# A change to a kernel

A Trainium2 kernel in raw Bass. Each change is traced through the code before it is run; then its result is given, and at the end why.

## The inputs

From the reference program:

~~~python
kernel_name = 'mk_seq_preln_d1_jaxref_r4_15a2a5'
~~~

The reference program's inputs, by name, type and shape:

~~~text
L0_attn_hidden_states: float32 [4, 1024, 512]
L0_attn_Wq: float32 [512, 2048]
L0_attn_Wk: float32 [512, 2048]
L0_attn_Wv: float32 [512, 2048]
L0_attn_conv_q: float32 [2048, 4]
L0_attn_conv_k: float32 [2048, 4]
L0_attn_conv_v: float32 [2048, 4]
L0_attn_Wf1: float32 [512, 128]
L0_attn_Wf2: float32 [128, 128]
L0_attn_Wb: float32 [512, 16]
L0_attn_A_log: float32 [16]
L0_attn_dt_bias: float32 [128]
L0_attn_Wg: float32 [512, 2048]
L0_attn_bg: float32 [2048]
L0_attn_norm_w: float32 [128]
L0_attn_Wo: float32 [2048, 512]
L0_ffn_gate_W: float32 [6, 512]
L0_ffn_W1: float32 [6, 512, 352]
L0_ffn_b1: float32 [6, 352]
L0_ffn_W2: float32 [6, 352, 512]
L0_ffn_b2: float32 [6, 512]
~~~

## The kernel

This version passes the check below. Parts that the changes do not touch are left out, as marked.

~~~python
from contextlib import ExitStack
import concourse.bass as bass
from concourse import mybir
P = 128
F32 = mybir.dt.float32
F32R = mybir.dt.float32r
I32 = mybir.dt.int32
U32 = mybir.dt.uint32
ALU = mybir.AluOpType
ACT = mybir.ActivationFunctionType
AX_X = mybir.AxisListType.X
class Step:
    def __init__(self, odd, z=None, par_z=None, z_first=False, a=None, par_a=None, m=None, par_m=None, jm=None,
                 m_first=False, b=None, par_b=None, jb=None, c=None, ends=False, e=None, he=None, je=None):
        self.odd = odd
        self.z, self.par_z, self.z_first = z, par_z, z_first
        self.a, self.par_a = a, par_a
        self.m, self.par_m, self.jm, self.m_first = m, par_m, jm, m_first
        self.b, self.par_b, self.jb = b, par_b, jb
        self.c, self.ends = c, ends
        self.e, self.he, self.je = e, he, je
class Signal:
    def __init__(self, sem, per):
        self.sem, self.per = sem, per
    def at(self, unit, k):
        return unit * self.per + k
def wait_apart(eng, sem, value, passed):
    eng.wait_ge(sem, value)
    eng.sem_inc(passed, 1)
def preln_delta_moe(nc, x, Wq, Wk, Wv, conv_q, conv_k, conv_v, Wf1, Wf2, Wb, A_log, dt_bias, Wg, bg,
                    norm_w, Wo, gate_W, W1, b1, W2, b2, out):
    B, T, D = x.shape
    H = A_log.shape[0]
    HC = Wq.shape[1]
    NG = Wf2.shape[1] // H
    GG = P // NG
    KC = D // P
    J = T // P
    UC = B * P
    TAPS = conv_q.shape[1]
    HALO = TAPS - 1
    LEVELS = 7
    SCALE = float(P) ** -0.5
    L2_EPS, LN_EPS = 1e-6, 1e-5
    E, _, FF = W1.shape
    FCH = [(0, 128), (128, 128), (256, FF - 256)]
    NF = len(FCH)
    assert HC == H * P and UC == 512 and H * NG == P and H % 2 == 0 and J % 2 == 0 and J > 2 and 256 < FF <= 384
    GRAIN = 2.0 ** 46
    assert 1 << LEVELS == P
    PRODUCTS = [(2 * UC - (2 * UC >> l), UC >> l) for l in range(LEVELS + 1)]
    PC = PRODUCTS[-1][0] + PRODUCTS[-1][1]
    y_scratch = nc.dram_tensor("y_scratch", [J, B, P, H, P], F32, kind="Internal").ap()
    beta_scratch = nc.dram_tensor("beta_scratch", [H, J, UC], F32, kind="Internal").ap()
    decay_scratch = nc.dram_tensor("decay_scratch", [H, NG, J, PC], F32, kind="Internal").ap()
    with ExitStack() as whole:
        bank = [whole.enter_context(nc.psum_tensor(f"bank{i}", [P, 512], F32)) for i in range(8)]
        ident = whole.enter_context(nc.sbuf_tensor("ident", [P, P], F32))
        ones = whole.enter_context(nc.sbuf_tensor("ones", [P, P], F32))
        ln_eps = whole.enter_context(nc.sbuf_tensor("ln_eps", [P, 1], F32))
# ... lines 61 to 64 left out
def attention(nc, ctx, env):
# ... lines 66 to 68 left out
    (B, T, D, H, NG, GG, KC, J, UC, TAPS, HALO, LEVELS, SCALE, L2_EPS, LN_EPS, GRAIN, PRODUCTS, PC) = (env[n] for n in (
        "B", "T", "D", "H", "NG", "GG", "KC", "J", "UC", "TAPS", "HALO", "LEVELS", "SCALE", "L2_EPS", "LN_EPS", "GRAIN",
        "PRODUCTS", "PC"))
    y_scratch, beta_scratch, decay_scratch = env["y_scratch"], env["beta_scratch"], env["decay_scratch"]
    bank, ident, ones, ln_eps = env["bank"], env["ident"], env["ones"], env["ln_eps"]
    def sb(name, shape, dt=F32):
        return ctx.enter_context(nc.sbuf_tensor(name, shape, dt))
    def sem(name):
        return ctx.enter_context(nc.semaphore(name))
    def signal(name, per):
        return Signal(sem(name), per)
    xT = sb("xT", [P, KC, J * UC])
    mean_ones = sb("mean_ones", [P, P])
    level_mask = sb("level_mask", [P, LEVELS, UC // 2])
    pairs = sb("pairs", [P, LEVELS, UC], F32R)
    all_pairs = sb("all_pairs", [P, 2, UC])
    state = sb("state", [P, UC])
    ident_r = sb("ident_r", [P, P], F32R)
    ones_r = sb("ones_r", [P, P], F32R)
    ident_each = sb("ident_each", [P, UC])
    ZI = sb("ZI", [P, LEVELS - 1, UC], F32R)
    norm_w_col = sb("norm_w_col", [P, 1])
    l2_eps = sb("l2_eps", [P, 1])
    with ExitStack() as c0:
        def sb0(name, shape, dt=F32):
            return c0.enter_context(nc.sbuf_tensor(name, shape, dt))
        def sem0(name):
            return c0.enter_context(nc.semaphore(name))
# ... lines 97 to 141 left out
        NCONST = 5 + NG
        ATANH = [2.0 / n for n in range(1, 16, 2)]
        SP_STEPS = 4 + len(ATANH)
# ... lines 145 to 158 left out
            def store(j):
                sp.wait_ge(beta_steps, j * 2 + 2)
                sp.dma_start(beta_scratch[:, bass.ds(j, 1), :].rearrange("h a c -> h (a c)"),
                             b_out[:]).then_inc(scratch_stored, 16)
                sp.wait_ge(products_ready, j * LEVELS + LEVELS)
                sp.dma_start(decay_scratch.rearrange("h g j c -> (h g) j c")[:, bass.ds(j, 1), :]
                             .rearrange("h a c -> h (a c)"), decay[:]).then_inc(scratch_stored, 16)
# ... lines 166 to 176 left out
        def _(pool):
# ... lines 178 to 185 left out
            nc.gpsimd.memset(level_mask[:], GRAIN).then_inc(pool_steps, 1)
            nc.gpsimd.memset(all_pairs[:, 1], 0.0)
            nc.gpsimd.memset(state[:], 0.0)
            pool.wait_ge(pool_steps, 3)
# ... lines 190 to 192 left out
            nc.gpsimd.tensor_copy(ident_each[:].rearrange("p (b t) -> p b t", b=B), each)
            nc.gpsimd.tensor_scalar(all_pairs[:, 0].rearrange("p (b t) -> p b t", b=B), each, -1.0, None, ALU.mult)
            for l in range(LEVELS - 1):
                nc.gpsimd.tensor_copy(ZI[:, l].rearrange("p (b t) -> p b t", b=B), each)
            for l in range(LEVELS):
                nc.gpsimd.tensor_scalar(pairs[:, l].rearrange("p (b t) -> p b t", b=B), each, 0.0, None, ALU.mult)
            for l in range(LEVELS):
                half, blocks = 1 << l, P >> (l + 1)
# ... lines 201 to 208 left out
            with pool.Fori(0, J) as j:
                pool.wait_ge(decay_ready, j + 1)
                for l in range(LEVELS):
                    if l > 0:
                        pool.wait_ge(products_ready, j * LEVELS + l)
                    (at, n), (to, _) = PRODUCTS[l:l + 2]
                    pair = decay[:, at:at + n].rearrange("p (m two) -> p m two", two=2)
                    nc.gpsimd.tensor_tensor(decay[:, to:to + n // 2], pair[:, :, 0], pair[:, :, 1],
                                            ALU.mult).then_inc(products_ready, 1)
# ... lines 218 to 244 left out
                def chained(k, ins):
                    ins.then_inc(sp_vec_steps, 1)
                    dve.wait_ge(sp_vec_steps, n + k)
# ... lines 248 to 268 left out
        def _(act):
# ... lines 270 to 274 left out
            def inverse_std(j):
                act.wait_ge(ln_steps, j * 4 + 2)
                nc.scalar.activation(log_var[:], mv[:, :, 1], ACT.Ln, bias=ln_eps[:, 0:1]).then_inc(ln_steps, 1)
                act.wait_ge(ln_steps, j * 4 + 3)
                nc.scalar.activation(rstd[:], log_var[:], ACT.Exp, scale=-0.5).then_inc(ln_steps, 1)
            def chunk(j, first):
                for k in range(KC):
                    act.wait_ge(x_transposed, j * KC + (k + 1))
                    nc.scalar.activation(xT[:, k, bass.ds(j * UC, UC)], bank[k][:], ACT.Copy).then_inc(xT_ready, 1)
                act.wait_ge(beta_logits_done, j + 1)
                if not first:
                    act.wait_ge(beta_steps, j * 2 - 1)
                nc.scalar.activation(b_exp[:], bank[5][0:H, :], ACT.Exp, scale=-1.0).then_inc(beta_exp_ready, 1)
                act.wait_ge(f1_done, j + 1)
                nc.scalar.activation(f1_sb[:], bank[4][:], ACT.Copy).then_inc(f1_ready, 1)
                if not first:
                    decays(j - 1)
# ... lines 292 to 297 left out
            def decays(j):
                act.wait_ge(softplus_ready, j + 1)
                act.wait_ge(scratch_stored, j * 32 + 32)
                nc.scalar.activation(decay[:, 0:UC], softplus[:], ACT.Exp, scale=rate_col[:, 0:1]).then_inc(decay_ready, 1)
# ... lines 302 to 348 left out
    KQ = sb("KQ", [P, 2, UC])
    KQ_scan = sb("KQ_scan", [P, 2, UC])
    KR = sb("KR", [P, UC])
    X = [sb(f"X{p}", [P, UC], F32R) for p in range(2)]
# ... lines 353 to 364 left out
    HEAD_LOADS = 8
    REFINEMENTS = 2
# ... lines 367 to 370 left out
    qk_projected = signal("qk_projected", 2)
    v_projected = signal("v_projected", 1)
    gate_projected = signal("gate_projected", 1)
    sums_done = signal("sums_done", 2)
    diag_done = signal("diag_done", 1)
    level_done = signal("level_done", LEVELS)
    z_done = signal("z_done", LEVELS - 1)
    x_done = signal("x_done", LEVELS - 1)
    t_done = signal("t_done", LEVELS - 1)
    k_transposed = signal("k_transposed", 1)
    u_done = signal("u_done", 1)
    product_done = signal("product_done", REFINEMENTS)
    correction_done = signal("correction_done", REFINEMENTS)
    o_state_done = signal("o_state_done", 1)
    delta_done = signal("delta_done", 1)
    o_done = signal("o_done", 1)
    s_done = signal("s_done", 1)
    y_sums_done = signal("y_sums_done", 1)
    qk_halo_ready, v_halo_ready = signal("qk_halo_ready", 1), signal("v_halo_ready", 1)
    qk_conv_steps, v_conv_steps = signal("qk_conv_steps", 2 * (TAPS - 1)), signal("v_conv_steps", TAPS - 1)
    qk_first_tap, v_first_tap = signal("qk_first_tap", 2), signal("v_first_tap", 1)
    state_ready = signal("state_ready", 1)
    chunk_decay_ready = signal("chunk_decay_ready", 1)
    residual_ready = signal("residual_ready", REFINEMENTS)
    delta_refined = signal("delta_refined", REFINEMENTS)
    hats_ready = signal("hats_ready", 1)
    unit_ready = signal("unit_ready", 1)
    scaled = signal("scaled", LEVELS)
    pairs_ready = signal("pairs_ready", LEVELS + 1)
    t1_ready = signal("t1_ready", 1)
    x1_ready = signal("x1_ready", 1)
    zi_ready = signal("zi_ready", LEVELS - 1)
    yg_ready = signal("yg_ready", 1)
    y_ready = signal("y_ready", 1)
    qk_pre_ready, v_pre_ready = signal("qk_pre_ready", 2), signal("v_pre_ready", 1)
    scan_ready = signal("scan_ready", 1)
    pairs_kept = signal("pairs_kept", 1)
    silu_ready = signal("silu_ready", 2)
    squares_ready = signal("squares_ready", 2)
    v_silu_ready = signal("v_silu_ready", 1)
    sums_taken = signal("sums_taken", 2)
    rnorm_ready = signal("rnorm_ready", 2)
    y_sums_free = sem("y_sums_free")
    y_rn_ready = signal("y_rn_ready", 1)
    gate_ready = signal("gate_ready", 1)
    x_ready = signal("x_ready", LEVELS - 1)
    t_ready = signal("t_ready", LEVELS - 2)
    k_rows_ready = signal("k_rows_ready", 1)
    u_ready = signal("u_ready", 1)
    u_kept = signal("u_kept", 1)
    delta_ready = signal("delta_ready", 1)
    y_sq_ready = signal("y_sq_ready", 1)
    square_ready = signal("square_ready", 2)
    squares_rest_ready = signal("squares_rest_ready", 2)
    keys_scaled = signal("keys_scaled", LEVELS)
    def wait(eng, sig, unit, k):
        eng.wait_ge(sig.sem, sig.at(unit, k))
    def cols(b):
        return slice(b * P, (b + 1) * P)
    def half_cols(b):
        return slice(b * (P // 2), (b + 1) * (P // 2))
    def halves(ap, l, which):
        if len(ap.shape) == 2:
            return ap.rearrange("p (m two s) -> p m two s", two=2, s=1 << l)[:, :, which, :]
        return ap.rearrange("p k (m two s) -> p k m two s", two=2, s=1 << l)[:, :, :, which, :]
    def products(odd, l):
        at, n = PRODUCTS[l]
        return decay_u[odd][:, at:at + n]
    def by_batch(ap):
        return ap.rearrange("p (b t) -> p b t", b=B)
    def on_each_batch(ap):
        return ap.unsqueeze(1).to_broadcast([P, B, P])
# ... lines 443 to 461 left out
    def _(sp):
        def load_head(h, par):
            at = bass.ds(h * P, P)
            for m, W in enumerate((Wq, Wk, Wv, Wg)):
                sp.dma_start(weights[par][:, m, :, :], W.rearrange("(k p) n -> p k n", p=P)[:, :, at]) \
                    .then_inc(head_loaded, 16)
            for m, c in enumerate((conv_q, conv_k, conv_v)):
                sp.dma_start(taps[par][:, m, :], c[at, :]).then_inc(head_loaded, 16)
            sp.dma_start(bg_col[par][:], bg.rearrange("(c o) -> c o", o=1)[at, :]).then_inc(head_loaded, 16)
        def load_unit(h, j, odd):
            sp.dma_start(beta_u[:], beta_scratch[bass.ds(h, 1), bass.ds(j, 1), :].rearrange("a b c -> (a b) c")
                         .to_broadcast([P, UC])).then_inc(unit_loaded.sem, 16)
            rows = decay_scratch[bass.ds(h, 1), :, bass.ds(j, 1), :].rearrange("a g b c -> (a g) (b c)")
            sp.dma_start(decay_u[odd][:], rows.unsqueeze(1).to_broadcast([NG, GG, PC])).then_inc(unit_loaded.sem, 16)
        def load_next(h, par):
            wait(sp, gate_ready, h * J - 1, 1)
            wait(sp, v_conv_steps, h * J - 1, TAPS - 1)
            load_head(h + 1, 1 - par)
# ... lines 480 to 493 left out
    def _(pe):
        def step(s):
# ... lines 496 to 514 left out
                    elif w == 2:
                        if a is not None:
                            wait(pe, qk_pre_ready, a, 1)
                        else:
                            wait(pe, v_pre_ready, b, 1)
                    elif a is not None:
                        wait(pe, qk_pre_ready, a, 2)
                    else:
                        wait(pe, gate_ready, c, 1)
                for k in ks:
                    last = nc.tensor.matmul(bank[w % 2][:], weights[par][:, w, k, :],
                                            xT[:, k, u % J * UC:(u % J + 1) * UC], start=k == 0, stop=k == KC - 1)
                if ks[-1] == KC - 1:
                    last.then_inc(done.sem, 1)
            def diagonal():
                if m is None:
                    return
                wait(pe, unit_ready, m, 1)
                if b is not None:
                    wait(pe, k_rows_ready, b, 1)
                for i in range(B):
                    last = nc.tensor.matmul(bank[4][:, cols(i)], KR[:, cols(i)], q_hat[:, cols(i)], start=True, stop=True)
                last.then_inc(diag_done.sem, 1)
            def level(l):
                if m is None:
                    return
                if l == 0:
                    wait(pe, unit_ready, m, 1)
                else:
                    wait(pe, scaled, m, l)
                    wait(pe, keys_scaled, m, l)
                    wait(pe, pairs_ready, m, l)
                to = bank[3 + l % 2][:].rearrange("p (k b m s) -> p k b m s", k=2, b=B, s=1 << l)
                for i in range(B):
                    last = nc.tensor.matmul(to[:, :, i], KR[:, cols(i)], halves(KQ[:, :, cols(i)], l, 1),
                                            start=True, stop=True)
                last.then_inc(level_done.sem, 1)
            def transpose_pairs():
                if m is None:
                    return
                wait(pe, pairs_ready, m, 2)
                if b is not None:
                    wait(pe, x_ready, b, LEVELS - 1)
                for i in range(B):
                    last = nc.tensor.matmul(bank[5][:, cols(i)], pairs[:, 0, cols(i)], ident_r[:], start=True, stop=True)
                last.then_inc(t_done.sem, 1)
            def inverse_z(l):
                if b is None:
                    return
                if l == 1:
                    wait(pe, t1_ready, b, 1)
                else:
                    wait(pe, t_ready, b, l - 1)
                for i in range(B):
                    last = nc.tensor.matmul(bank[5][:, half_cols(i)], pairs[:, l, cols(i)], halves(T_inv[:, cols(i)], l, 0),
                                            start=True, stop=True)
                last.then_inc(z_done.sem, 1)
            def inverse_xt(l):
                if b is None:
# ... lines 574 to 605 left out
            def apply_inverse(u, to):
                for i in range(B):
                    last = nc.tensor.matmul(bank[7][:, cols(i)], X[u % 2][:, cols(i)], to[:, cols(i)], start=True, stop=True)
                return last
# ... lines 610 to 622 left out
            def output_of_state():
                if b is None:
                    return
                if c is not None:
                    wait(pe, yg_ready, c, 1)
                for i in range(B):
                    last = nc.tensor.matmul(bank[6][:, cols(i)], state[:, cols(i)], KQ_scan[:, 1, cols(i)], start=i == 0,
                                            stop=False, skip_group_check=True)
                last.then_inc(o_state_done.sem, 1)
            def first_delta():
                if b is None:
                    return
                wait(pe, x_ready, b, LEVELS - 1)
                wait(pe, u_ready, b, 1)
                wait(pe, u_kept, b, 1)
                apply_inverse(b, U_r).then_inc(delta_done.sem, 1)
            def refine(u, n):
                if u is None:
                    return
                if n == 0:
                    wait(pe, pairs_kept, u, 1)
                    wait(pe, delta_ready, u, 1)
                else:
                    wait(pe, delta_refined, u, n)
                for i in range(B):
                    last = nc.tensor.matmul(bank[7][:, cols(i)], pairs_scan[u % 2][:, 0, cols(i)], delta[:, cols(i)],
                                            start=True, stop=True)
                last.then_inc(product_done.sem, 1)
            def correct_by_residual(n):
                if c is None:
                    return
                wait(pe, residual_ready, c, n + 1)
                apply_inverse(c, residual).then_inc(correction_done.sem, 1)
            def output():
                if c is None:
                    return
                wait(pe, delta_refined, c, REFINEMENTS)
                for i in range(B):
                    last = nc.tensor.matmul(bank[6][:, cols(i)], delta[:, cols(i)], pairs_scan[c % 2][:, 1, cols(i)],
                                            start=False, stop=i == B - 1, skip_group_check=True)
                last.then_inc(o_done.sem, 1)
            def next_state():
                if c is None:
                    return
                for i in range(B):
                    last = nc.tensor.matmul(bank[7][:, cols(i)], k_rows[c % 2][:, cols(i)], delta[:, cols(i)], start=True,
                                            stop=True)
                last.then_inc(s_done.sem, 1)
            def transpose_keys():
                if m is None:
                    return
                wait(pe, keys_scaled, m, LEVELS)
                wait(pe, pairs_ready, m, LEVELS)
                for i in range(B):
                    last = nc.tensor.transpose(bank[4][:, cols(i)], KR[:, cols(i)], ident[:])
                last.then_inc(k_transposed.sem, 1)
            def y_sums():
                if c is None:
                    return
                if a is not None:
                    wait(pe, sums_taken, a, 2)
                wait(pe, y_sq_ready, c, 1)
                nc.tensor.matmul(bank[2][:], mean_ones[:], y_sq[:], start=True, stop=True).then_inc(y_sums_done.sem, 1)
            correct_by_residual(0)
            project(2, (0, 1))
            inverse_z(1)
            project(2, (2,))
            diagonal()
            level(0)
            inverse_xt(1)
            refine(c, 1)
            project(2, (3,))
            inverse_z(2)
            level(1)
            project(3, (0,))
            inverse_xt(2)
            correct_by_residual(1)
            project(3, (1,))
            inverse_z(3)
            project(3, (2,))
            level(2)
# ... lines 704 to 736 left out
    def _(dve):
        dve.sem_inc(state_ready.sem, 1)
        def step(s):
            z, a, m, b, c, e = s.z, s.a, s.m, s.b, s.c, s.e
            def halo(u, first, before, steps, per, rows, ready):
                if u is None:
                    return
                if before is not None:
                    wait(dve, steps, before, per)
                if first:
                    nc.vector.memset(pre[:, rows, :, 0:HALO], 0.0).then_inc(ready.sem, 1)
                else:
                    nc.vector.tensor_copy(pre[:, rows, :, 0:HALO], pre[:, rows, :, P:P + HALO]).then_inc(ready.sem, 1)
            def convolve(w, which=range(1, TAPS)):
                u, par = (a, s.par_a) if w < 2 else (m, s.par_m)
                if u is None:
                    return
                steps, n = (qk_conv_steps, w * (TAPS - 1)) if w < 2 else (v_conv_steps, 0)
                for t in which:
                    if t == 1:
                        wait(dve, qk_first_tap if w < 2 else v_first_tap, u, w + 1 if w < 2 else 1)
                    else:
                        wait(dve, steps, u, n + t - 1)
                    nc.vector.scalar_tensor_tensor(conv[:, w], pre[:, w, :, t:t + P], taps[par][:, w, t:t + 1], conv[:, w],
                                                   ALU.mult, ALU.add).then_inc(steps.sem, 1)
            def scale(l):
                if m is None:
                    return
                wait(dve, level_done, m, l + 1)
                if l == 0:
                    wait(dve, unit_ready, m, 1)
                else:
                    wait(dve, scaled, m, l)
                blocks = UC >> (l + 1)
                pair = products(1 - s.odd, l).rearrange("p (m two) -> p m two", two=2)
                second_halves = halves(KQ[:], l, 1)
                nc.vector.tensor_tensor(second_halves, second_halves,
                                        pair[:, :, 0:1].unsqueeze(1).to_broadcast([P, 2, blocks, 1 << l]),
                                        ALU.mult).then_inc(scaled.sem, 1)
            def keep_diagonal():
                if m is None:
                    return
                wait_apart(dve, diag_done.sem, diag_done.at(m, 1), dve_waits_passed)
                if b is not None:
                    wait_apart(dve, pairs_kept.sem, pairs_kept.at(b, 1), dve_waits_passed)
                nc.vector.copy_predicated(by_batch(all_pairs[:, 1]), on_each_batch(ident[:].bitcast(I32)),
                                          by_batch(bank[4][:])).then_inc(pairs_ready.sem, 1)
            def keep_pairs(l):
                if m is None:
                    return
                src = bank[3 + l % 2][:].rearrange("p (k m s) -> p k m s", k=2, s=1 << l)
                mask = level_mask[:, l].rearrange("p (m s) -> p m s", s=1 << l)
                wait_apart(dve, pairs_ready.sem, pairs_ready.at(m, l + 1), dve_waits_passed)
                nc.vector.copy_predicated(halves(all_pairs[:], l, 1),
                                          mask.bitcast(I32).unsqueeze(1).to_broadcast([P, 2, UC >> (l + 1), 1 << l]), src)
                if b is not None:
                    if l == 0:
                        wait(dve, x1_ready, b, 1)
                        wait(dve, t_done, b, 1)
                    else:
                        wait(dve, z_done, b, l)
                nc.vector.scalar_tensor_tensor(halves(pairs[:, l], l, 1), src[:, 0], 1.0 / GRAIN, mask, ALU.mult,
                                               ALU.mult).then_inc(pairs_ready.sem, 1)
            def first_inverse():
                if m is None:
                    return
                wait(dve, t_done, m, 1)
                nc.vector.tensor_tensor(T_inv[:], bank[5][:], ident_each[:], ALU.add).then_inc(t1_ready.sem, 1)
            def add_identity_to_z(l):
                if b is None:
                    return
                wait(dve, z_done, b, l)
                nc.vector.tensor_tensor(halves(ZI[:, l - 1], l, 0),
                                        bank[5][:, 0:UC // 2].rearrange("p (m s) -> p m s", s=1 << l),
                                        halves(ident_each[:], l, 0), ALU.add).then_inc(zi_ready.sem, 1)
            def take_residual(u, n):
                if u is None:
                    return
                wait(dve, product_done, u, n + 1)
                if n == 0:
                    wait(dve, u_kept, u, 1)
                nc.vector.tensor_tensor(residual[:], bank[7][:], U_sb[:], ALU.add).then_inc(residual_ready.sem, 1)
            def correct_delta(n):
                if c is None:
                    return
                wait(dve, correction_done, c, n + 1)
                if n >= 1:
                    wait(dve, delta_refined, c, n)
                nc.vector.tensor_tensor(delta[:], delta[:], bank[7][:], ALU.add).then_inc(delta_refined.sem, 1)
            def gated_output():
                if c is None:
                    return
                wait(dve, o_done, c, 1)
                wait(dve, gate_ready, c, 1)
                nc.vector.tensor_tensor(yg[:], bank[6][:], gate[:], ALU.mult).then_inc(yg_ready.sem, 1)
            def next_state():
                if c is None:
                    return
                wait(dve, s_done, c, 1)
                if s.ends:
                    nc.vector.memset(state[:], 0.0).then_inc(state_ready.sem, 1)
                else:
                    wait(dve, chunk_decay_ready, c, 1)
                    for i in range(B):
                        last = nc.vector.scalar_tensor_tensor(state[:, cols(i)], state[:, cols(i)], chunk_decay[c % 2][:, i:i + 1],
                                                              bank[7][:, cols(i)], ALU.mult, ALU.add)
                    last.then_inc(state_ready.sem, 1)
            def keep_chunk_decay():
                if m is None:
                    return
                nc.vector.tensor_copy(chunk_decay[m % 2][:], products(m % 2, LEVELS)).then_inc(chunk_decay_ready.sem, 1)
            def normalised_output():
                if e is None:
                    return
                wait(dve, y_rn_ready, e, 1)
                nc.vector.scalar_tensor_tensor(y_out[:], yg[:], norm_w_col[:, 0:1], y_rn[:], ALU.mult,
                                               ALU.mult).then_inc(y_ready.sem, 1)
            def hats():
                if a is None:
                    return
                wait(dve, rnorm_ready, a, 2)
                nc.vector.tensor_tensor(k_hat, silu[:, 1], rnorm[:, 1], ALU.mult)
                nc.vector.scalar_tensor_tensor(q_hat, silu[:, 0], SCALE, rnorm[:, 0], ALU.mult,
                                               ALU.mult).then_inc(hats_ready.sem, 1)
            def unit_inputs():
# ... lines 862 to 872 left out
                nc.vector.tensor_tensor(KQ[:, 1], q_hat, decay, ALU.mult).then_inc(unit_ready.sem, 1)
            halo(m, s.m_first, b, v_conv_steps, TAPS - 1, slice(2, 3), v_halo_ready)
            correct_delta(0)
            add_identity_to_z(1)
            keep_diagonal()
            scale(0)
            keep_pairs(0)
            normalised_output()
            take_residual(c, 1)
            add_identity_to_z(2)
            convolve(0, (1,))
            scale(1)
            keep_pairs(1)
            convolve(0, (2,))
            correct_delta(1)
            add_identity_to_z(3)
            scale(2)
            keep_pairs(2)
            convolve(0, (3,))
            convolve(1, (1,))
            gated_output()
            add_identity_to_z(4)
            scale(3)
            keep_pairs(3)
            convolve(1, (2, 3))
            next_state()
            halo(z, s.z_first, a, qk_conv_steps, 2 * (TAPS - 1), slice(0, 2), qk_halo_ready)
            add_identity_to_z(5)
            scale(4)
            keep_pairs(4)
            convolve(2, (1, 2))
            add_identity_to_z(6)
            scale(5)
            keep_pairs(5)
            convolve(2, (3,))
            scale(LEVELS - 1)
            keep_pairs(LEVELS - 1)
            hats()
            take_residual(b, 0)
            keep_chunk_decay()
            unit_inputs()
            first_inverse()
        walk(dve, step)
    @block.scalar
    def _(act):
        def step(s):
            z, a, m, b, c, e = s.z, s.a, s.m, s.b, s.c, s.e
            def take_projection(w):
                u = z if w < 2 else m
                if u is None:
                    return
                projected, halo_ready, ready, n = (qk_projected, qk_halo_ready, qk_pre_ready, w + 1) if w < 2 else \
                    (v_projected, v_halo_ready, v_pre_ready, 1)
                wait(act, projected, u, n)
                if w != 1:
                    wait(act, halo_ready, u, 1)
                nc.scalar.activation(pre[:, w, :, HALO:HALO + P], by_batch(bank[w % 2][:]),
                                     ACT.Copy).then_inc(ready.sem, 1)
            def first_tap(w):
                u, before, par = (z, a, s.par_z) if w < 2 else (m, b, s.par_m)
                if u is None:
                    return
                ready, n, tapped = (qk_pre_ready, w + 1, qk_first_tap) if w < 2 else (v_pre_ready, 1, v_first_tap)
                wait(act, ready, u, n)
                if w == 1:
                    wait(act, qk_halo_ready, u, 1)
                if before is not None:
                    if w < 2:
                        wait(act, squares_rest_ready, before, w + 1)
                    else:
                        wait(act, v_silu_ready, before, 1)
                nc.scalar.activation(conv[:, w], pre[:, w, :, 0:P], ACT.Copy,
                                     scale=taps[par][:, w, 0:1]).then_inc(tapped.sem, 1)
            def silu_squares(w):
                if a is None:
                    return
                wait(act, qk_conv_steps, a, (w + 1) * (TAPS - 1))
                if w == 0 and m is not None:
                    wait(act, diag_done, m, 1)
                    wait(act, unit_ready, m, 1)
                nc.scalar.activation(silu[:, w], conv[:, w].rearrange("p b t -> p (b t)"),
                                     ACT.Silu).then_inc(silu_ready.sem, 1)
                wait(act, silu_ready, a, w + 1)
                nc.scalar.activation(squares[:, w], silu[:, w], ACT.Square).then_inc(squares_ready.sem, 1)
            def silu_v():
                if b is None:
                    return
                wait(act, v_conv_steps, b, TAPS - 1)
                nc.scalar.activation(v_u[:], conv[:, 2].rearrange("p b t -> p (b t)"),
                                     ACT.Silu).then_inc(v_silu_ready.sem, 1)
            def silu_gate():
                if b is None:
                    return
                wait(act, gate_projected, b, 1)
                nc.scalar.activation(gate[:], bank[1][:], ACT.Silu, bias=bg_col[s.par_b][:, 0:1]).then_inc(gate_ready.sem, 1)
            def inverse_norm(w):
                if a is None:
                    return
                wait(act, sums_done, a, w + 1)
                if w == 0 and m is not None:
                    wait(act, unit_ready, m, 1)
                nc.scalar.activation(rnorm[:, w], bank[2][:], ACT.Ln, bias=l2_eps[:, 0:1]).then_inc(sums_taken.sem, 1)
                wait(act, sums_taken, a, w + 1)
                nc.scalar.activation(rnorm[:, w], rnorm[:, w], ACT.Exp, scale=-0.5).then_inc(rnorm_ready.sem, 1)
            def take_t(l):
                if b is None:
                    return
                wait(act, t_done, b, l + 1)
                nc.scalar.activation(halves(T_inv[:], l, 0), bank[5][:, 0:UC // 2].rearrange("p (m s) -> p m s", s=1 << l),
                                     ACT.Copy).then_inc(t_ready.sem, 1)
            def take_x(l):
                if b is None:
                    return
                wait(act, x_done, b, l)
                nc.scalar.activation(halves(X[b % 2][:], l, 1), bank[2][:, 0:UC // 2].rearrange("p (m s) -> p m s", s=1 << l),
                                     ACT.Copy).then_inc(x_ready.sem, 1)
            def take_right_side():
                if b is None:
                    return
                wait(act, u_done, b, 1)
                nc.scalar.activation(U_r[:], bank[7][:], ACT.Copy).then_inc(u_ready.sem, 1)
                nc.scalar.activation(U_sb[:], bank[7][:], ACT.Copy).then_inc(u_kept.sem, 1)
            def take_delta():
                if b is None:
                    return
                wait(act, delta_done, b, 1)
                nc.scalar.activation(delta[:], bank[7][:], ACT.Copy).then_inc(delta_ready.sem, 1)
            def square_output():
                if c is None:
                    return
                wait(act, yg_ready, c, 1)
                nc.scalar.activation(y_sq[:], yg[:], ACT.Square).then_inc(y_sq_ready.sem, 1)
            def keep_scaled():
                if m is None:
                    return
                wait(act, scaled, m, LEVELS)
                if b is not None:
                    wait(act, o_state_done, b, 1)
                nc.scalar.activation(KQ_scan[:], KQ[:], ACT.Copy).then_inc(scan_ready.sem, 1)
            def keep_rows():
                if m is None:
                    return
                wait(act, k_transposed, m, 1)
                nc.scalar.activation(k_rows[m % 2][:], bank[4][:], ACT.Copy).then_inc(k_rows_ready.sem, 1)
            def keep_all_pairs():
                if m is None:
                    return
                wait(act, pairs_ready, m, LEVELS + 1)
                nc.scalar.activation(pairs_scan[m % 2][:], all_pairs[:], ACT.Copy).then_inc(pairs_kept.sem, 1)
            def inverse_rms():
                if c is None:
                    return
                if c >= 1:
                    act.wait_ge(y_stored, 16 * c)
                wait(act, y_sums_done, c, 1)
                nc.scalar.activation(y_rn[:], bank[2][:], ACT.Ln, bias=ln_eps[:, 0:1]).then_inc(y_sums_free, 1)
                act.wait_ge(y_sums_free, c + 1)
                nc.scalar.activation(y_rn[:], y_rn[:], ACT.Exp, scale=-0.5).then_inc(y_rn_ready.sem, 1)
            def store_output():
                if e is None:
                    return
                wait(act, y_ready, e, 1)
                act.dma_start(y_scratch[s.je, :, :, s.he, :].rearrange("b v t -> v b t"),
                              by_batch(y_out[:])).then_inc(y_stored, 16)
            silu_v()
            take_t(1)
            take_x(1)
            store_output()
            take_projection(2)
            first_tap(2)
            take_t(2)
            take_x(2)
            take_t(3)
            take_x(3)
            silu_squares(0)
            square_output()
            silu_gate()
            take_t(4)
            take_x(4)
            silu_squares(1)
            take_t(5)
            take_x(5)
            take_right_side()
            take_x(6)
            take_projection(0)
            nc.scalar.preload_act_table_set("natural_log_exp_and_others")
            take_delta()
            inverse_norm(0)
            first_tap(0)
            inverse_norm(1)
            keep_scaled()
            keep_rows()
            inverse_rms()
            keep_all_pairs()
            take_projection(1)
            first_tap(1)
        walk(act, step)
        act.wait_ge(y_stored, 16 * H * J)
    @block.gpsimd
    def _(pool):
        def scale_keys(u, odd, l):
            if l == 0:
                wait_apart(pool, unit_ready.sem, unit_ready.at(u, 1), pool_waits_passed)
            else:
                wait_apart(pool, scaled.sem, scaled.at(u, l), pool_waits_passed)
                wait_apart(pool, keys_scaled.sem, keys_scaled.at(u, l), pool_waits_passed)
            wait_apart(pool, level_done.sem, level_done.at(u, l + 1), pool_waits_passed)
            first_halves = halves(KR[:], l, 0)
            second = products(odd, l).rearrange("p (m two) -> p m two", two=2)[:, :, 1:2]
            nc.gpsimd.tensor_tensor(first_halves, first_halves, second.to_broadcast([P, UC >> (l + 1), 1 << l]),
                                    ALU.mult).then_inc(keys_scaled.sem, 1)
        def squares_left(u, w):
            if u is None:
                return
            wait_apart(pool, silu_ready.sem, silu_ready.at(u, w + 1), pool_waits_passed)
            nc.gpsimd.tensor_tensor(conv[:, w].rearrange("p b t -> p (b t)"), silu[:, w], silu[:, w],
                                    ALU.mult).then_inc(square_ready.sem, 1)
            wait_apart(pool, square_ready.sem, square_ready.at(u, w + 1), pool_waits_passed)
            wait_apart(pool, squares_ready.sem, squares_ready.at(u, w + 1), pool_waits_passed)
            nc.gpsimd.tensor_tensor(squares_rest[:, w], conv[:, w].rearrange("p b t -> p (b t)"), squares[:, w],
                                    ALU.subtract).then_inc(squares_rest_ready.sem, 1)
        def first_x(u, before):
            wait_apart(pool, pairs_ready.sem, pairs_ready.at(u, 2), pool_waits_passed)
            if before is not None:
                wait_apart(pool, correction_done.sem, correction_done.at(before, REFINEMENTS), pool_waits_passed)
            nc.gpsimd.tensor_tensor(X[u % 2][:], pairs[:, 0], ident_each[:], ALU.add).then_inc(x1_ready.sem, 1)
        def step(s):
            if s.m is None:
                squares_left(s.a, 0)
                squares_left(s.a, 1)
                return
            for l in range(LEVELS):
                if l >= LEVELS - 2:
                    squares_left(s.a, l - (LEVELS - 2))
                scale_keys(s.m, 1 - s.odd, l)
                if l == 1:
                    first_x(s.m, s.c)
        walk(pool, step)
def mixture(nc, ctx, env):
    (x, Wo, gate_W, W1, b1, W2, b2, out, y_scratch, bank, ident, ones, ln_eps) = (env[n] for n in (
        "x", "Wo", "gate_W", "W1", "b1", "W2", "b2", "out", "y_scratch", "bank", "ident", "ones", "ln_eps"))
    (B, T, D, H, KC, J, E, FF, FCH, NF, LN_EPS) = (env[n] for n in (
        "B", "T", "D", "H", "KC", "J", "E", "FF", "FCH", "NF", "LN_EPS"))
    TOP = 2
    HALVES = T // 512
    GROUPS = HALVES * TOP * NF
    LAST = FCH[-1][1]
    BIAS_ROW = LAST
    assert LAST < P and LAST % 32 == 0
    QUARTERS = 4
    HQ = H // QUARTERS
    SUM_AT, LOGITS_AT, EXPS_AT, SPREAD_AT = 0, min(1, J - 2), min(2, J - 2), J - 2
    def sb(name, shape, dt=F32):
        return ctx.enter_context(nc.sbuf_tensor(name, shape, dt))
    def sem(name):
        return ctx.enter_context(nc.semaphore(name))
# ... lines 1129 to 1186 left out
    EXPERT_LOADS = 16 * TOP * 3
    FIRST_LOADS = 16 * 3
    ROUTE_STEPS = 7
# ... lines 1190 to 1192 left out
        def load_tile(b, j):
            n = b * J + j
            if n >= 2:
                sp.wait_ge(x1_ready, n - 1)
            sp.dma_start(y_in[j % 2][:], y_scratch[j, b].rearrange("v h t -> v h t")).then_inc(tile_loaded[j % 2], 16)
            sp.dma_start(x_in[j % 2][:], x[b, j * P:(j + 1) * P, :]).then_inc(tile_loaded[j % 2], 16)
# ... lines 1199 to 1233 left out
    def _(pe):
        def transpose_tile(b, j):
            n = b * J + j
            pe.wait_ge(xn_ready, n + 1)
            if n >= 2:
                pe.wait_ge(xnT_ready, n - 1)
            for k in range(KC):
                last = nc.tensor.transpose(bank[2 + j % 2][:, k * P:(k + 1) * P], xn[j % 2][:, k * P:(k + 1) * P], ident[:])
            last.then_inc(xn_transposed, 1)
        def attend_tile(b, j):
            n = b * J + j
            pe.wait_ge(tile_loaded[j % 2], 32 * (n // 2 + 1))
            if n >= 2:
                pe.wait_ge(x1_ready, n - 1)
            for h in range(H):
                if n == 0 and h % HQ == 0:
                    pe.wait_ge(wo_loaded[h // HQ], 16)
                last = nc.tensor.matmul(bank[j % 2][:], y_in[j % 2][:, h, :], wo[:, h, :], start=h == 0, stop=h == H - 1)
            last.then_inc(attn_done, 1)
        def gate_logits(b):
            if b == 0:
                pe.wait_ge(gate_loaded, 16 * KC)
            pe.wait_ge(token_sum_ready, b + 1)
            if b >= 1:
                pe.wait_ge(o_ready, min(b, B - 2) * J)
            for k in range(KC):
                last = nc.tensor.matmul(bank[6][0:1, 0:E], token_sum[:, k:k + 1], gate_w[:, k, :], start=k == 0, stop=k == KC - 1)
            last.then_inc(logits_done, 1)
        def spread_share(b):
            pe.wait_ge(share_ready, b + 1)
            nc.tensor.matmul(bank[7][:, 0:TOP], ones[0:1, :], share[:], start=True, stop=True).then_inc(share_spread, 1)
        def widen(b, t, n, c):
            g = (t * TOP + n) * NF + c
            f0, fn = FCH[c]
            if t == 0 and c == 0:
                pe.wait_ge(first_loaded[n], b * FIRST_LOADS + FIRST_LOADS)
            if b * GROUPS + g >= 2:
                pe.wait_ge(h_ready, b * GROUPS + g - 1)
            for k in range(KC):
                last = nc.tensor.matmul(bank[4 + g % 2][0:fn, :], w1[:, n, k, f0:f0 + fn],
                                        xnT[b % 2][:, k, t * 512:(t + 1) * 512], start=k == 0, stop=k == KC - 1)
            last.then_inc(h_done, 1)
        def narrow(b, j):
            if b * J + j >= 2:
                pe.wait_ge(o_ready, b * J + j - 1)
            for n in range(TOP):
                for c, (f0, fn) in enumerate(FCH):
                    rows = fn + 1 if c == NF - 1 else fn
                    last = nc.tensor.matmul(bank[6 + j % 2][:], hT[0:rows, n, c, j * P:(j + 1) * P], w2_share[0:rows, n, c],
                                            start=n == 0 and c == 0, stop=n == TOP - 1 and c == NF - 1)
            last.then_inc(ffn_done, 1)
# ... lines 1285 to 1331 left out
        def sum_tokens(b):
            dve.wait_ge(xnT_ready, b * J + J)
            nc.vector.tensor_reduce(token_sum[:], xnT[b % 2][:], AX_X, ALU.add).then_inc(token_sum_ready, 1)
        def chained(b, k, ins):
            ins.then_inc(route_steps, 1)
            dve.wait_ge(route_steps, b * ROUTE_STEPS + k)
        def choose(b):
            dve.wait_ge(logits_done, b + 1)
            chained(b, 1, nc.vector.tensor_scalar(logits[:, 0:E], bank[6][0:1, 0:E], 1.0 / T, None, ALU.mult))
            chained(b, 2, nc.vector.max(top_val[:], logits[:]))
            nc.vector.max_index(top_idx[:], top_val[:], logits[:]).then_inc(choice_ready, 1)
            chained(b, 3, nc.vector.tensor_scalar(neg_max[:], top_val[:, 0:1], -1.0, None, ALU.mult))
        def weigh(b):
            dve.wait_ge(exps_ready, b * 2 + 2)
            chained(b, 4, nc.vector.reciprocal(inv_sum[:], exp_sum[:]))
            chained(b, 5, nc.vector.tensor_scalar(top_prob[:], top_exp[:], inv_sum[:], None, ALU.mult))
            chained(b, 6, nc.vector.tensor_tensor(prob_sum[:], top_prob[:, 0:1], top_prob[:, 1:2], ALU.add))
            chained(b, 7, nc.vector.reciprocal(inv_prob[:], prob_sum[:]))
            nc.vector.tensor_scalar(share[:], top_prob[:], inv_prob[:], None, ALU.mult).then_inc(share_ready, 1)
        def take_spread(b):
            dve.wait_ge(share_spread, b + 1)
            nc.vector.tensor_copy(share_all[:], bank[7][:, 0:TOP]).then_inc(spread_ready, 1)
        def scale_experts(b):
            dve.wait_ge(experts_loaded, b * EXPERT_LOADS + EXPERT_LOADS)
            dve.wait_ge(spread_ready, b + 1)
            if b >= 1:
                dve.wait_ge(ffn_done, b * J)
            for n in range(TOP):
                nc.vector.tensor_scalar(w2_share[:, n, 0:2], w2[:, n, 0:2], share_all[:, n:n + 1], None, ALU.mult)
                last = nc.vector.tensor_scalar(w2_share[0:LAST + 1, n, 2], w2[0:LAST + 1, n, 2], share_all[0:LAST + 1, n:n + 1],
                                               None, ALU.mult)
            last.then_inc(w2_ready, 1)
        def finish_tile(b, j):
            n = b * J + j
            dve.wait_ge(ffn_done, n + 1)
            if n >= 2:
                dve.wait_ge(out_stored[j % 2], 16 * (n // 2))
            nc.vector.tensor_tensor(o_out[j % 2][:], bank[6 + j % 2][:], x1[b % 2][:, j], ALU.add).then_inc(o_ready, 1)
# ... lines 1370 to 1397 left out
    def _(act):
        def normalise_tile(b, j):
            n = b * J + j
            act.wait_ge(ln_steps, 4 * n + 2)
            nc.scalar.activation(log_var[:], mv[:, 1:2], ACT.Ln, bias=ln_eps[:, 0:1]).then_inc(ln_steps, 1)
            act.wait_ge(ln_steps, 4 * n + 3)
            nc.scalar.activation(rstd[:], log_var[:], ACT.Exp, scale=-0.5).then_inc(ln_steps, 1)
        def take_transposed(b, j):
            act.wait_ge(xn_transposed, b * J + j + 1)
            nc.scalar.activation(xnT[b % 2][:, :, j * P:(j + 1) * P], bank[2 + j % 2][:].rearrange("p (k t) -> p k t", k=KC),
                                 ACT.Copy).then_inc(xnT_ready, 1)
        def exponents(b):
            act.wait_ge(route_steps, b * ROUTE_STEPS + 3)
            nc.scalar.activation(exps[:], logits[:, 0:E], ACT.Exp, bias=neg_max[:], accum_out=exp_sum[:]).then_inc(exps_ready, 1)
            nc.scalar.activation(top_exp[:], top_val[:, 0:TOP], ACT.Exp, bias=neg_max[:]).then_inc(exps_ready, 1)
        def gelus(b, then):
            g = 0
            for t in range(HALVES):
                for n in range(TOP):
                    for c, (f0, fn) in enumerate(FCH):
                        act.wait_ge(h_done, b * GROUPS + (g + 1))
                        nc.scalar.activation(hT[0:fn, n, c, t * 512:(t + 1) * 512], bank[4 + g % 2][0:fn, :], ACT.Gelu,
                                             bias=b1_col[0:fn, n, c:c + 1]).then_inc(h_ready, 1)
                        if then is not None and g == min(4, GROUPS - 3):
                            exponents(then)
                        g += 1
        def store_tiles(b):
            for j in range(J):
                act.wait_ge(o_ready, b * J + (j + 1))
                act.dma_start(out[b, j * P:(j + 1) * P, :], o_out[j % 2][:]).then_inc(out_stored[j % 2], 16)
# ... lines 1428 to 1447 left out
_INS = ["hidden_states", "Wq", "Wk", "Wv", "conv_q", "conv_k", "conv_v", "Wf1", "Wf2", "Wb", "A_log", "dt_bias", "Wg",
        "bg", "norm_w", "Wo"]
_INS = ["L0_attn_" + n for n in _INS] + ["L0_ffn_" + n for n in ("gate_W", "W1", "b1", "W2", "b2")]
def kernel(**inputs):
# ... lines 1452 to 1457 left out
    for name in _INS:
        a = _np.ascontiguousarray(inputs[name])
        arrays[f"in_{name}"] = a
        args.append(nc.dram_tensor(f"in_{name}", a.shape, _mybir.dt.from_np(a.dtype), kind="ExternalInput").ap())
    shape = inputs["L0_attn_hidden_states"].shape
    args.append(nc.dram_tensor("out_0", shape, _mybir.dt.from_np(_np.dtype("float32")), kind="ExternalOutput").ap())
# ... lines 1464 to 1467 left out
~~~

## The check

Each version is built for the chip and then run in the instruction-level simulator with its race detector on. The run must end, and the outputs must be finite and agree with the reference within bounds. A version can fail by a data race, a semaphore race, a deadlock, NaN or inf, wrong values, a read of memory that it has not written, or a refusal by the build. The simulator fills memory that was never written with NaN and refuses most reads of bytes that still belong to an earlier tile. The race detector takes semaphore waits and drains, with what follows from them, as order. Queue order serves between TensorE's matmuls and transposes, except in the row-tile case below; on another engine it does not order a compute instruction's write after an earlier compute instruction's read, whatever the distance. It also counts as data races, when nothing orders them, two engines on one PSUM bank and 32-partition quadrant, reads included; two matmuls from different row tiles of one tiling mode into one bank and quadrant; and two Pool instructions in which different Q7 cores both read or both write the same 16 partitions, the cores being counted from each operand's start partition. A wait on an engine's compute instruction covers its earlier compute instructions. Most reads of SBUF or PSUM bytes last written under another tensor's name are refused, padding included.

## Change 1, to the kernel above

~~~diff
--- before.py
+++ after.py
@@ -396,7 +396,8 @@
     hats_ready = signal("hats_ready", 1)
     unit_ready = signal("unit_ready", 1)
     scaled = signal("scaled", LEVELS)
-    pairs_ready = signal("pairs_ready", LEVELS + 1)
+    pairs_ready = signal("pairs_ready", LEVELS - 1)
+    upper_pairs_ready = signal("upper_pairs_ready", 2)
     t1_ready = signal("t1_ready", 1)
     x1_ready = signal("x1_ready", 1)
     zi_ready = signal("zi_ready", LEVELS - 1)
@@ -540,6 +541,8 @@
                     return
                 if l == 0:
                     wait(pe, unit_ready, m, 1)
+                    if b is not None:
+                        wait(pe, upper_pairs_ready, b, 2)
                 else:
                     wait(pe, scaled, m, l)
                     wait(pe, keys_scaled, m, l)
@@ -672,7 +675,7 @@
                 if m is None:
                     return
                 wait(pe, keys_scaled, m, LEVELS)
-                wait(pe, pairs_ready, m, LEVELS)
+                wait(pe, upper_pairs_ready, m, 1)
                 for i in range(B):
                     last = nc.tensor.transpose(bank[4][:, cols(i)], KR[:, cols(i)], ident[:])
                 last.then_inc(k_transposed.sem, 1)
@@ -903,10 +906,8 @@
             convolve(2, (1, 2))
             add_identity_to_z(6)
             scale(5)
-            keep_pairs(5)
             convolve(2, (3,))
             scale(LEVELS - 1)
-            keep_pairs(LEVELS - 1)
             hats()
             take_residual(b, 0)
             keep_chunk_decay()
@@ -1002,6 +1003,23 @@
                     return
                 wait(act, yg_ready, c, 1)
                 nc.scalar.activation(y_sq[:], yg[:], ACT.Square).then_inc(y_sq_ready.sem, 1)
+            def keep_upper_pairs(l):
+                if m is None:
+                    return
+                wait(act, level_done, m, l + 1)
+                if b is not None:
+                    wait(act, z_done, b, l)
+                    wait(act, pairs_kept, b, 1)
+                wait(act, pairs_ready, m, LEVELS - 1)
+                size = 1 << l
+                src = bank[3 + l % 2][:].rearrange("p (k b m s) -> p k b m s", k=2, b=B, s=size)
+                both = all_pairs[:].rearrange("p k (b m two s) -> p k b m two s", b=B, two=2, s=size)
+                keys = pairs[:, l].rearrange("p (b m two s) -> p b m two s", b=B, two=2, s=size)
+                for i in range(P // (2 * size)):
+                    rows = slice(2 * size * i, 2 * size * i + size)
+                    nc.scalar.activation(both[rows, :, :, i, 1], src[rows, :, :, i], ACT.Copy)
+                    last = nc.scalar.activation(keys[rows, :, i, 1], src[rows, 0, :, i], ACT.Copy)
+                last.then_inc(upper_pairs_ready.sem, 1)
             def keep_scaled():
                 if m is None:
                     return
@@ -1017,7 +1035,8 @@
             def keep_all_pairs():
                 if m is None:
                     return
-                wait(act, pairs_ready, m, LEVELS + 1)
+                wait(act, pairs_ready, m, LEVELS - 1)
+                wait(act, upper_pairs_ready, m, 2)
                 nc.scalar.activation(pairs_scan[m % 2][:], all_pairs[:], ACT.Copy).then_inc(pairs_kept.sem, 1)
             def inverse_rms():
                 if c is None:
@@ -1058,9 +1077,11 @@
             nc.scalar.preload_act_table_set("natural_log_exp_and_others")
             take_delta()
             inverse_norm(0)
+            keep_upper_pairs(5)
             first_tap(0)
             inverse_norm(1)
             keep_scaled()
+            keep_upper_pairs(6)
             keep_rows()
             inverse_rms()
             keep_all_pairs()
~~~

### Trace

1. The diff, hunk by hunk.
- `pairs_ready` goes from `LEVELS + 1` = 8 to 6 per unit. A new semaphore `upper_pairs_ready` has 2 per unit.
- PE `level(0)` gains a wait on `upper_pairs_ready` of b, 2 (bank 3).
- PE `transpose_keys` waits on `upper_pairs_ready` m, 1 instead of `pairs_ready` m, 7 (bank 4).
- DVE loses `keep_pairs(5)` and `keep_pairs(6)`.
- ACT gains `keep_upper_pairs(l)`, which reads bank 4 (l=5) or bank 3 (l=6) and writes `all_pairs` and `pairs[:, l]`.
- ACT `keep_all_pairs` waits on both signals.
- ACT calls level 5 after `inverse_norm(0)` and level 6 after `keep_scaled()`.

2. Counts. `keep_diagonal` gives 1 and `keep_pairs(0..4)` give 5, so 6 per unit, which matches the new `per`. For unit 0 the values are 1..6, for unit 1 they are 7..12. `keep_pairs(4)` waits for at(m, 5). `level(6)` waits for at(m, 6). `first_x` and `transpose_pairs` wait for at(m, 2). No printed wait asks for more than 6. `upper_pairs_ready` is incremented once at the end of each call: 1 and 2 for unit 0, 3 and 4 for unit 1.

3. Shapes. For l=5, size=32, `src` splits 512 as k=2, b=4, m=2, s=32. `both` splits each 512 as b=4, m=2, two=2, s=32. i=0 takes rows 0:32 and columns 32..63 of each batch; i=1 takes rows 64:96 and columns 96..127. For l=6, m=1, i=0: rows 0:64, columns 64..127. Source and destination are [rows, 2, 4, size] for `both` and [rows, 4, size] for `keys`. Starts are partitions 0 and 64. Three free dimensions fit the 4-D operand layout that the Trainium skill's SBUF page describes. ACT reads PSUM and writes SBUF, both legal; `pairs` is F32R, as are `X` and `U_r`, which ACT already writes.

4. Are the values the same? The old line computed src / GRAIN * mask, mask being GRAIN or 0. The mask body is left out, but level l joins keys of first halves (`scale_keys` scales `halves(KR, l, 0)`) with queries of second halves (`scale` uses `halves(KQ, l, 1)`). The rows taken are first-half keys and the columns second-half queries, so the block is the one required. Scaling by powers of two changes only values far below any bound. Unwritten rows of `pairs[:, 5]` and `pairs[:, 6]` must be zero: Pool writes `each * 0.0` into every `pairs[:, l]`. `all_pairs` outside the block starts at 0, or minus identity in [:, 0]. Nothing becomes unwritten.

5. Bank 4. `level(5)` writes it after `pairs_ready` m, 5, meaning `keep_pairs(3)` has read level 3. ACT reads it after `level_done` m, 6. The next PE writer is `transpose_keys`, which waits for `upper_pairs_ready` m, 1. Then `keep_rows` reads, and the next `diagonal` waits for `k_rows_ready` b. No other printed access overlaps, and PE works in bank 3 at `level(6)`.

6. Bank 3. `level(6)` waits for `pairs_ready` m, 6, so `keep_pairs(4)` has left it. ACT reads after `level_done` m, 7. The next writer is the following step's `level(0)`: `wait(pe, upper_pairs_ready, b, 2)` closes it. For the first unit b is None and no earlier `keep_upper_pairs(6)` read exists.

7. `pairs[:, 5]` and `pairs[:, 6]`. Could ACT overwrite while `inverse_z(l)` of b reads? `wait(act, z_done, b, l)` closes it. Could `inverse_z(6)` read before the new write is visible, in the tail where m is None and `level(0)` returns early? It waits for `t_ready` b, 5, set by `take_t(5)`, an ACT instruction later than `keep_upper_pairs(6)` of that unit; a wait on it covers earlier ones. The same holds for level 5 through `t_ready` b, 4. `inverse_xt` is partly left out.

8. `all_pairs`. ACT's old read in `keep_all_pairs` of b against its new write: queue order would not serve, but `wait(act, pairs_kept, b, 1)` does. DVE's predicated writes name all partitions, so their order with ACT matters: ACT waits for all six `pairs_ready`, and the next DVE write, `keep_diagonal`, waits for `pairs_kept` b, which follows `upper_pairs_ready` 2. The two upper levels write disjoint rectangles. `keep_all_pairs` waits for both counts before reading.

9. Orders the removed DVE calls used to carry. `keep_all_pairs` overwrites `pairs_scan[m % 2]`, read by PE `output()` of c. Formerly `pairs_ready` 8 followed `gated_output`'s wait on `o_done`. Now `pairs_ready` 6 comes from `keep_pairs(4)`, still after `gated_output()` in the DVE program, so the order survives. The removed waits on `z_done` b, 5 and 6 are repeated in `add_identity_to_z(5)` and (6). The removed `level_done` protection is in `scale(5)` and `scale(6)`. `T_inv` in `first_inverse` keeps `t_done` m, 1, after PE's earlier reads.

10. Deadlock around `keep_upper_pairs(5)`. It holds back ACT's `first_tap(0)` and `inverse_norm(1)`. Part of the PE order is left out. Could PE need `inverse_norm(1)` before `level(5)`, through `y_sums` waiting on `sums_taken` a, 2? That needs the second sums, whose Pool input `squares_left(a, 1)` follows `scale_keys(5)`, which waits for `level_done` m, 6. So in the working kernel `level(5)` already precedes `y_sums` on PE. `inverse_norm(0)` is ahead of the new call, so the second sums can get `sums_taken` 1. DVE before `keep_pairs(4)` needs `gate_ready`, `v_first_tap` and `s_done`, none from later ACT code; `hats` comes later.

11. Deadlock around `keep_upper_pairs(6)`. `keep_scaled` before it waits for `scaled` m, 7, which `scale(6)` sets only after `level_done` m, 7. `add_identity_to_z(6)` precedes `scale(5)`, so `z_done` b, 6 exists as well. The call adds no new block. `transpose_keys` needs only count 1, so `keep_rows` can be fed. The next step's `level(0)` waits only on a finished previous step's work.

12. ACT functions: `Copy` is in every set, so the preloaded set serves. Buffer space is unchanged and one semaphore is added. The `walk` body is left out; the new waits use the same `Signal` arithmetic as the others.

13. Weighing. No fault was found in counts, addresses, bank use or order. The riskiest new access is the reuse of bank 3 across steps, closed by `wait(pe, upper_pairs_ready, b, 2)`; next is ACT's overwrite of `all_pairs`, closed by `wait(act, pairs_kept, b, 1)`. What remains uncertain is in the omitted PE lines. The forecast is a pass.

Verdict before the run: it passes the check (chance of passing: 86 in 100).

### Result

The version passed the check. It also gave the right result on a Trainium2 chip.

## Why change 1 passed

A near version failed with a data race:

~~~text
RaceCondition: Single-core race (core 0)
WRITE(all_pairs) without proper synchronization with prior op WRITE(all_pairs) which is DVE instruction #253, but this WRITE is only synchronized with DVE instructions through #252.
Prior Instruction I-32295 : DVE CopyPredicated out=[dt.float32@all_pairs_set+16:[[1024, 128], [32, 32], [1, 16]]] in=[dt.int32@level_mask_set+1024:[[1792, 128], [0, 2], [1, 256]], dt.float32@bank3_set:[[512, 128], [1, 512]]] 
Current Instruction I-47572 : ACT Activation wait:S[level_done]>=6 out=[dt.float32@all_pairs_set+32:[[1024, 32], [128, 8], [1, 32]]] in=[dt.float32@bank4_set:[[512, 32], [64, 8], [1, 32]], 0, 1, 0] func=ActivationFunctionType.Copy 
~~~

From that version to this one:

~~~diff
--- before.py
+++ after.py
@@ -1011,4 +1011,5 @@
                     wait(act, z_done, b, l)
                     wait(act, pairs_kept, b, 1)
+                wait(act, pairs_ready, m, LEVELS - 1)
                 size = 1 << l
                 src = bank[3 + l % 2][:].rearrange("p (k b m s) -> p k b m s", k=2, b=B, s=size)
~~~

The riskiest place is the move of levels 5 and 6 of `all_pairs` from DVE to ACT. `keep_pairs(4)` still runs a DVE `copy_predicated` into `all_pairs` over all 128 partitions, and its address pattern crosses the rectangle that `keep_upper_pairs(5)` writes: columns 48..63 of rows 0..31, for example.

`wait(act, pairs_ready, m, LEVELS - 1)` closes this. The sixth increment sits on the DVE instruction that follows that copy, and a wait on an engine's compute instruction covers its earlier compute instructions.

The near version lacks only that line. It still has `wait(act, level_done, m, l + 1)`, which the message shows as `level_done>=6`. PE's `level(5)` waits for `scaled` m, 5 from `scale(4)` and `pairs_ready` m, 5 from `keep_pairs(3)`. Order therefore reaches `scale(4)`, likely #252, and not the next DVE instruction. The message names that one as #253: a CopyPredicated from bank3 with 16-column runs, which is level 4.

The rule comes from the check and the message: engines need a semaphore between overlapping writes. The names and counts come from the code. The mask appears to leave the shared elements untouched, but its body is left out. Whether the missing wait would harm a chip is not run.

The trace in hindsight. The forecast was right. Step 8 decided it: it noted that DVE's predicated writes "name all partitions" and cited the wait for all six `pairs_ready`, the line missing from the near version.

Step 10 is false in "DVE before `keep_pairs(4)` needs `gate_ready`, `v_first_tap` and `s_done`": `convolve(2, (1, 2))`, which waits for `v_first_tap`, comes after `keep_pairs(4)`.

Step 10 also guesses at `sums`, whose body is left out. Steps 4, 7 and 12 touch left-out parts: the mask body, `inverse_xt` and `walk`.

The pass settles the deadlock and value doubts for the version run. Step 13 ranked bank 3 first, while the near run exercised the `all_pairs` order of step 8.

To carry over. When part of a buffer's writes moves to another engine, check that the new writer waits for the old engine's last remaining overlapping write. A predicated copy should be counted over its whole address pattern, and a wait reached through a third engine may stop one instruction short.
